# A change to a kernel

A Trainium2 kernel in raw Bass. Each change is traced through the code before it is run; then its result is given, and at the end why.

## The inputs

The reference program's inputs, by name, type and shape:

~~~text
x: float32 [4, 256, 256]
fside_BxSxS_0: float32 [4, 256, 256]
cond_512: float32 [4, 64]
L0_cond_w: float32 [256]
L0_cond_u: float32 [256]
L0_ffn_Wr: float32 [256, 8]
L0_ffn_We: float32 [8, 256, 256]
L0_ffn_be: float32 [8, 256]
L1_cond_w: float32 [256]
L1_cond_u: float32 [256]
L1_ffn_Wr: float32 [8, 256]
L1_ffn_Wg: float32 [8, 176, 256]
L1_ffn_Wu: float32 [8, 176, 256]
L1_ffn_Wd: float32 [8, 256, 176]
L2_cond_w: float32 [256]
L2_cond_u: float32 [256]
L2_ffn_gate_w: float32 [256, 8]
L2_ffn_w1: float32 [8, 256, 128]
L2_ffn_b1: float32 [8, 128]
L2_ffn_w2: float32 [8, 128, 256]
L2_ffn_b2: float32 [8, 256]
L2_ffn_shared_w1: float32 [256, 256]
L2_ffn_shared_b1: float32 [256]
L2_ffn_shared_w2: float32 [256, 256]
L2_ffn_shared_b2: float32 [256]
L3_cond_w: float32 [256]
L3_cond_u: float32 [256]
L3_ffn_gate_w: float32 [60, 256]
L3_ffn_shared_gate_w: float32 [1, 256]
L3_ffn_w13: float32 [60, 352, 256]
L3_ffn_w2: float32 [60, 256, 176]
L3_ffn_se_gate_up_w: float32 [1408, 256]
L3_ffn_se_down_w: float32 [256, 704]
~~~

## The kernel

This version passes the check below. Parts that the changes do not touch are left out, as marked.

~~~python
from contextlib import ExitStack
import numpy as np
import concourse.bass as bass
from concourse import mybir
# ... lines 5 to 10 stand in the diff
ACT = mybir.ActivationFunctionType
AX = mybir.AxisListType
B, T, C = 4, 256, 256
N = B * T
KC = C // P
TT = N // P
HALF = 512
LAYERS = 4
SEGS = KC * B
E = 8
# ... lines 21 to 25 left out
E3, K3 = 60, 4
ISH = 704
# ... lines 28 to 35 stand in the diff
            return ctx.enter_context(nc.sbuf_tensor(name, shape, dt))
        def sem(name):
            return ctx.enter_context(nc.semaphore(name))
        xT = sb("xT", [P, KC, N])
        kv = sb("kv", [P, KC, N])
# ... lines 41 to 47 stand in the diff
        yT = sb("yT", [P, KC, N])
        ident = sb("ident", [P, P])
        identb = sb("identb", [P, P], BF16)
        tri = sb("tri", [P, 3, P], BF16)
        sel = sb("sel", [P, E + CH1 + CH2 + 1, P], BF16)
        iota = sb("iota", [P, P])
        pcol = sb("pcol", [P, 1])
        scanmask1 = sb("scanmask1", [P, E * 2 * TT])
        scanmask3 = sb("scanmask3", [P, E3 * TT])
        tbl8 = sb("tbl8", [P, TT])
        wu = sb("wu", [P, 2, LAYERS, KC])
        cond = sb("cond", [P, B, 64])
        tf = sb("tf", [P, B])
        tfhalf = sb("tfhalf", [P, B])
        tfout = sb("tfout", [P, B])
        tfout8 = sb("tfout8", [P, SEGS])
# ... lines 64 to 75 stand in the diff
        biasp = sb("biasp", [P, 2, 3, C], BF16)
        biasr = sb("biasr", [P, 2, C])
# ... lines 78 to 83 left out
        gates = sb("gates", [P, TT, E + 1])
        g3 = sb("g3", [P, TT, P], BF16)
        gT = sb("gT", [P, N], BF16)
        lg = sb("lg", [P, TT, E3 + 1])
        mx = sb("mx", [P, TT, 8])
# ... lines 89 to 100 stand in the diff
        tincl = sb("tincl", [P, E3])
        tbase = sb("tbase", [P, E3])
        ones60 = sb("ones60", [P, E3])
# ... lines 104 to 119 stand in the diff
        hT3 = sb("hT3", [IH, 2, 2 * P])
        o3 = sb("o3", [P, RING, C])
# ... lines 122 to 124 left out
        w13 = [tile[:, 0:KC * 2 * I1] for tile in weights3]
        w2 = [tile[0:IH, KC * 2 * I1:KC * 2 * I1 + 2 * C] for tile in weights3]
# ... lines 127 to 135 stand in the diff
        ps_w = ctx.enter_context(nc.psum_tensor("ps_w", [P, HALF], F32))
        ps_m = ctx.enter_context(nc.psum_tensor("ps_m", [P, HALF], F32))
        ps_wb = ps_w[:, :].bitcast(BF16)
        in_cond, in_w, in_kv, in_x = sem("in_cond"), sem("in_w"), sem("in_kv"), sem("in_x")
        in_const = sem("in_const")
        tf_sum, tf_sig, tf_ready = sem("tf_sum"), sem("tf_sig"), sem("tf_ready")
# ... lines 142 to 153 stand in the diff
        class Ffn:
            def __init__(self, name, chunks):
                self.n = chunks
                self.w_in = [sem(f"{name}_w_in0"), sem(f"{name}_w_in1")]
                self.g_done = sem(f"{name}_g_done")
                self.u_done = sem(f"{name}_u_done")
                self.w_done = sem(f"{name}_w_done")
                self.g_read = sem(f"{name}_g_read")
# ... lines 162 to 168 left out
        onehots, tok_ps, tok_ready = sem("onehots"), sem("tok_ps"), sem("tok_ready")
        sgate_in, sgate_out = sem("sgate_in"), sem("sgate_out")
        w13_tile = [sem(f"w13_tile{r}") for r in range(RING)]
        w2_tile = [sem(f"w2_tile{r}") for r in range(RING)]
        x_tile = [sem(f"x_tile{r}") for r in range(RING)]
        o_tile = [sem(f"o_tile{r}") for r in range(RING)]
        tcol, xt_ps, xt_sb = sem("tcol"), sem("xt_ps"), sem("xt_sb")
        gu_ps, sg_sb, h_sb = sem("gu_ps"), sem("sg_sb"), sem("h_sb")
# ... lines 177 to 183 stand in the diff
            body(0, 0)
            body(1, 1)
            with eng.Fori(1, looped) as i:
                body(2 * i, 0)
                body(2 * i + 1, 1)
            for j in range(2 * looped, n):
# ... lines 190 to 195 stand in the diff
        @block.sync
        def _(sp):
            sp.dma_start(cond[:, :, :], t["cond"].rearrange("b d -> (b d)").partition_broadcast(P)
# ... lines 199 to 212 stand in the diff
                sp.dma_start(bias[r:r + E + 1, 1, :], t["b2"]).then_inc(bias_in, 16)
            def load_chunks(f, src, width):
                def body(j, slot):
                    if not (isinstance(j, int) and j < 2):
                        sp.wait_ge(f.h_used, 2 * j - 2)
                    sp.dma_start(wring[:, slot, 0:width],
                                 src[bass.ds(j * P, P), :]).then_inc(f.w_in[slot], 16)
# ... lines 220 to 247 left out
            with sp.Fori(0, TT) as i:
                sp.wait_ge(fin_ready, i + 1)
                sp.dma_start(t["out"][bass.ds(i * P, P), :],
                             fin[:, bass.ds(i, 1), :].rearrange("p a c -> p (a c)")).then_inc(out_done, 16)
            sp.wait_ge(out_done, 16 * TT)
        @block.tensor
        def _(pe):
# ... lines 255 to 262 stand in the diff
                last.then_inc(lg_done, 1)
            def turn_gates(l):
                pe.wait_ge(gate_split, l + 1)
                for k in range(TT):
                    last = nc.tensor.transpose(ps_wb[:, k * P:(k + 1) * P], g3[:, k, :], identb[:, :])
                last.then_inc(gT_ps, 1)
                pe.wait_ge(gT_ready, l + 1)
# ... lines 270 to 302 left out
            def gated(f, has_up, row_of, opened):
# ... lines 304 to 311 left out
                def body(j, slot):
                    for h in range(2):
# ... lines 314 to 323 left out
                        if has_up:
                            if not start:
                                pe.wait_ge(f.u_read, q)
                            for k in range(KC):
                                last = mm(ps_u[:, :], wring[:, slot, C + k * P:C + (k + 1) * P],
                                          yT[:, k, h * HALF:(h + 1) * HALF], start=(k == 0), stop=(k == KC - 1))
                            last.then_inc(f.u_done, 1)
                        spread(f, q, row_of(j), h)
                        if not start:
                            down(q - 1, j if h else j - 1, slot if h else 1 - slot, 1 - h,
                                 isinstance(q, int) and q == 2 * f.n - 1)
                n = f.n
# ... lines 336 to 345 stand in the diff
            turn_gates(2)
            add_bias(1)
            gated(f2, False, lambda j: j + (E + CH1), True)
            router(3, router3, E3 + 1)
            for k in range(TT):
                for c in range(KC):
                    last = nc.tensor.transpose(ps_acc[:, k // 4, (k % 4) * C + c * P:(k % 4) * C + (c + 1) * P],
# ... lines 353 to 368 stand in the diff
            xt_bank = [ps_acc[:, 0, 0:C], ps_acc[:, 0, HALF:HALF + C]]
            gu_bank = [ps_acc[:, 1, 0:2 * I1], ps_acc[:, 1, HALF:HALF + 2 * I1]]
# ... lines 371 to 423 left out
                for r in range(RING):
                    tile_step(RING * i + r, r, i)
# ... lines 426 to 431 stand in the diff
                if k >= 2:
                    pe.wait_ge(fin_ready, k - 1)
                for c in range(KC):
                    last = nc.tensor.transpose([ps_g, ps_u][k % 2][:, c * P:(c + 1) * P],
                                               xT[:, c, k * P:(k + 1) * P], ident[:, :])
                last.then_inc(xo_ps, 1)
# ... lines 438 to 456 stand in the diff
                for n, (c, h) in enumerate(QUARTERS):
                    if l:
                        act.wait_ge(x_upd, 4 * (l - 1) + n + 1)
                    fn(quarter(yT, c, h), quarter(xT, c, h), ACT.Sigmoid).then_inc(y_sig, 1)
            def softmax_exp(n, tile):
                act.wait_ge(exp_in, n)
                fn(tile, tile, ACT.Exp).then_inc(exp_out, 1)
            def copy_gT(l):
                act.wait_ge(gT_ps, l + 1)
                nc.scalar.copy(gT[:, :], ps_wb).then_inc(gT_ready, 1)
            def activate(f, func, bias_of, skip_u):
                def body(j, slot):
                    if bias_of:
                        nc.scalar.copy(b1_col[:, slot:slot + 1], b1[:, bass.ds(j, 1)]).then_inc(b1_ready, 1)
                    for h in range(2):
# ... lines 472 to 479 left out
                        fn(act_h[:, h, :], ps_g[:, :], func, **kw).then_inc(f.g_read, 1)
                over_pairs(act, f.n, body)
# ... lines 482 to 489 stand in the diff
            softmax_exp(3, small[:, 0, :])
            copy_gT(2)
            activate(f2, ACT.Gelu, True, True)
            input_sigmoid(3)
            for k in range(4):
                act.wait_ge(yt_ps, k + 1)
                nc.scalar.copy(y_tok[:, 2 * k:2 * k + 2, :].rearrange("p k c -> p (k c)"),
# ... lines 497 to 504 stand in the diff
            def tile_step(j, r, lap):
                static = isinstance(j, int)
# ... lines 507 to 526 left out
            act.wait_ge(tok_ready, 1)
            nc.scalar.copy(xgT[:, 0, :], xt_bank[0]).then_inc(xt_sb, 1)
# ... lines 529 to 531 left out
            with act.Fori(2, n_loop) as i:
                for r in range(RING):
# ... lines 534 to 551 stand in the diff
                if not (isinstance(j, int) and j < RING):
                    pool.wait_ge(xt_ps, j - RING + 1)
                nc.gpsimd.tensor_copy(tok_col[:, r:r + 1], tok_i[:, bass.ds(j, 1)]).then_inc(tcol, 1)
                pool.wait_ge(tcol, j + 1)
                pool.nop(nofuse=True)
                nc.gpsimd.indirect_dma_start(
                    xg[:, r, :], None, t["y_rows"],
                    bass.IndirectOffsetOnAxis(ap=tok_col[:, r:r + 1], axis=0)).then_inc(x_tile[r], 16)
# ... lines 560 to 578 left out
        def _(dve):
            v = nc.vector
            n_steps = [0]
            def link(ins):
                n_steps[0] += 1
                ins.then_inc(dve_step, 1)
                dve.wait_ge(dve_step, n_steps[0])
            def go(ins):
                n_steps[0] += 1
                ins.then_inc(dve_step, 1)
            def split(hi, mid, lo, whole, rest, done):
                link(v.tensor_copy(hi, whole))
                link(v.tensor_tensor(rest, whole, hi, ALU.subtract))
# ... lines 592 to 674 stand in the diff
                split(g3[:, :, 0:n], g3[:, :, GCOLS:GCOLS + n], g3[:, :, 2 * GCOLS:2 * GCOLS + n],
                      gates[:, :, 0:n], r1[:, :, 0:n], gate_split)
            def weigh(out, k, w, n_exp):
                return v.tensor_tensor(out, oh[:, k, :, 0:n_exp], w.unsqueeze(2).broadcast_to([P, TT, n_exp]),
                                       ALU.mult)
# ... lines 680 to 688 stand in the diff
                link(v.tensor_tensor(small[:, 3, :], small[:, 0, :], small[:, 2, :], ALU.mult))
                go(weigh(r1[:, :, 0:E], 0, small[:, 2, :], E))
# ... lines 691 to 714 stand in the diff
                    dve.wait_ge(f0.w_done, q + 1)
                    if not (isinstance(q, int) and q < 2):
                        dve.wait_ge(f0.h_used, q - 1)
# ... lines 718 to 724 stand in the diff
                    for h in range(2):
                        q = 2 * j + h
                        dve.wait_ge(f.g_read, q + 1)
                        src = act_h[:, h, :]
                        if has_up:
# ... lines 730 to 732 left out
                            v.tensor_tensor(prod_h[:, h, :], act_h[:, h, :], ps_u[:, :], ALU.mult).then_inc(f.u_read, 1)
                            dve.wait_ge(f.u_read, q + 1)
                            src = prod_h[:, h, :]
                        dve.wait_ge(f.w_done, q + 1)
                        if not (isinstance(q, int) and q < 2):
# ... lines 738 to 744 stand in the diff
                    for slot in range(2):
                        body(2 * i + slot, slot, None if l_mix is None else 2 * i + (slot - 2))
                if f.n % 2:
                    body(f.n - 1, 0, None)
# ... lines 749 to 767 stand in the diff
            link(v.tensor_scalar(cum[:, 0:n1], cum[:, 0:n1], float(CAP), None, ALU.is_le))
            for k in range(2):
                link(weigh([r1, r2][k][:, :, 0:E], k, small[:, 3 + k, :], E))
                link(v.tensor_tensor([r1, r2][k][:, :, 0:E], [r1, r2][k][:, :, 0:E],
                                     cum[:, 0:n1].rearrange("p (e k) -> p k e", e=E)[:, k * TT:(k + 1) * TT, :],
# ... lines 773 to 847 stand in the diff
                static = isinstance(j, int)
                if not static or j < MAXTILES:
# ... lines 850 to 852 left out
                    v.tensor_tensor(h3[:, r % 2, :], sg3[:, r % 2, :], gu_bank[r % 2][:, I1:2 * I1],
                                    ALU.mult).then_inc(h_sb, 1)
# ... lines 855 to 888 left out
def kernel(**inputs):
# ... lines 890 to 893 left out
    def channel_major(x):
        return np.ascontiguousarray(x.reshape(-1, KC, P).transpose(2, 1, 0))
# ... lines 896 to 912 left out
    routers = np.stack([cols(a["L0_ffn_Wr"]), cols(a["L1_ffn_Wr"].T), cols(a["L2_ffn_gate_w"])], 1)
# ... lines 914 to 920 stand in the diff
        expert = np.full(P, min(row, E))
        if E <= j < E + CH1:
            expert = (P * (j - E) + q) // I1
        for part in range(3):
            sel[part * GCOLS + expert, j, q] = 1
    n1, n3 = 2 * TT, TT
# ... lines 927 to 933 stand in the diff
        "scanmask3": np.tile((np.arange(E3 * n3) % n3 > 0).astype(f32), (P, 1)),
        "tbl8": np.tile((P * np.arange(TT)).astype(f32), (P, 1)),
# ... lines 936 to 955 left out
~~~

## The check

Each version is built for the chip and then run in the instruction-level simulator with its race detector on. The run must end, and the outputs must be finite and agree with the reference within bounds. A version can fail by a data race, a semaphore race, a deadlock, NaN or inf, wrong values, a read of memory that it has not written, or a refusal by the build. The simulator fills memory that was never written with NaN and refuses most reads of bytes that still belong to an earlier tile.

## Change 1, to the kernel above

~~~diff
--- before.py
+++ after.py
@@ -5,6 +5,7 @@
 P = 128
 F32 = mybir.dt.float32
 BF16 = mybir.dt.bfloat16
+F16 = mybir.dt.float16
 I32 = mybir.dt.int32
 U32 = mybir.dt.uint32
 ALU = mybir.AluOpType
@@ -28,8 +29,10 @@
 CH3 = -(-ISH // P)
 IH = I1 // 2
 MAXTILES = E3 + (K3 * N - E3) // P
+TILE_COLS = MAXTILES + MAXTILES % 2
 RING = 6
-M_STEPS = 11
+SUMS = 6
+QUOT = 3
 def build(nc, t):
     with ExitStack() as ctx:
         def sb(name, shape, dt=F32):
@@ -41,7 +44,6 @@
         ek = sb("ek", [P, KC, N])
         ekv = sb("ekv", [P, KC, N])
         euk = sb("euk", [P, LAYERS, KC, N])
-        cnum = sb("cnum", [P, 2, KC, N])
         ekr = sb("ekr", [P, KC, N])
         ekvr = sb("ekvr", [P, KC, N])
         mix = sb("mix", [P, KC, N])
@@ -64,12 +66,13 @@
         ew = sb("ew", [P, LAYERS, KC])
         base_decay = sb("base_decay", [P, LAYERS, KC])
         decay = sb("decay", [P, LAYERS, SEGS])
-        nf = sb("nf", [P, T])
-        nb = sb("nb", [P, T])
-        num = sb("num", [P, T])
-        df = sb("df", [P, T])
-        db = sb("db", [P, T])
-        rden = sb("rden", [P, T])
+        nf = sb("nf", [P, 2, T])
+        nb = sb("nb", [P, 2, T])
+        df = sb("df", [P, 2, T])
+        db = sb("db", [P, 2, T])
+        rden = sb("rden", [P, 2, T])
+        now_d = sb("now_d", [P, T])
+        now_n = sb("now_n", [P, T])
         routers = sb("routers", [P, 3, KC, E])
         router3 = sb("router3", [P, KC, E3 + 1])
         bias = sb("bias", [P, 2, C])
@@ -89,12 +92,15 @@
         ix = sb("ix", [P, TT, 8], U32)
         ixf = sb("ixf", [P, K3, TT])
         small = sb("small", [P, 8, TT])
-        oh = sb("oh", [P, K3, TT, E3])
-        ohb = sb("ohb", [P, 2 * TT, E], BF16)
+        sum_e = sb("sum_e", [P, TT])
+        rsum_e = sb("rsum_e", [P, TT])
+        oh = sb("oh", [P, K3, TT, E3], BF16)
+        ex = sb("ex", [P, TT, E3 + K3])
+        iota16 = sb("iota16", [P, P], F16)
+        token = sb("token", [P, TT])
+        slots4 = sb("slots4", [P, K3, TT, E3])
         r1 = sb("r1", [P, TT, E3])
         r2 = sb("r2", [P, TT, E3])
-        r3 = sb("r3", [P, TT, E3])
-        mask3 = sb("mask3", [P, TT, E3], BF16)
         tot = sb("tot", [P, E3 * TT])
         cum = sb("cum", [P, E3 * TT])
         tiles3 = sb("tiles3", [P, E3])
@@ -104,16 +110,11 @@
         te_f = sb("te_f", [P, 1])
         te_i = sb("te_i", [P, 1], I32)
         te_row = sb("te_row", [1, P], I32)
-        rank_k = sb("rank_k", [P, K3, TT])
-        base_k = sb("base_k", [P, K3, TT])
-        rank_i = sb("rank_i", [P, 3, K3 * TT], I32)
-        rank_f = sb("rank_f", [P, 3, K3 * TT])
-        slot_f = sb("slot_f", [P, K3 * TT])
+        place_i = sb("place_i", [P, 2, K3 * TT], I32)
+        place_f = sb("place_f", [P, 3, K3 * TT])
         slot_i = sb("slot_i", [P, K3 * TT], I32)
-        tok_f = sb("tok_f", [P, P])
         tok_i = sb("tok_i", [P, P], I32)
         tok_col = sb("tok_col", [P, RING], I32)
-        slot_cols = sb("slot_cols", [P, 2 * K3], I32)
         xgT = sb("xgT", [P, 2, C])
         sg3 = sb("sg3", [P, 2, I1])
         h3 = sb("h3", [P, 2, I1])
@@ -127,9 +128,9 @@
         yk = euk[:, :, :, :].rearrange("p l c (k t) -> p (l c k) t", t=C)
         fin = mix[:, :, :].rearrange("p c (k t) -> p (c k) t", t=C)
         y_tok = euk[:, 2, :, :].rearrange("p c (k t) -> p (c k) t", t=C)
-        def onehot_place(tile):
-            return tile.rearrange("p c n -> p (c n)").bitcast(BF16).rearrange("p (k m) -> p k m", m=P)
-        in_tile, of_tile, of_tile_t = onehot_place(cnum[:, 0]), onehot_place(cnum[:, 1]), onehot_place(ekr[:, :, :])
+        in_tile = (ekr[:, :, :].rearrange("p c n -> p (c n)").bitcast(F16)
+                   .rearrange("p (k m) -> p k m", m=P))
+        of_tile = sb("of_tile", [P, K3 * TT, TILE_COLS], F16)
         ps_acc = ctx.enter_context(nc.psum_tensor("ps_acc", [P, KC, N], F32))
         ps_g = ctx.enter_context(nc.psum_tensor("ps_g", [P, HALF], F32))
         ps_u = ctx.enter_context(nc.psum_tensor("ps_u", [P, HALF], F32))
@@ -142,12 +143,13 @@
         dec_act, dec_ready = sem("dec_act"), sem("dec_ready")
         kmin, ek_ready, ekv_ready, ukmin, euk_ready = (sem("kmin"), sem("ek_ready"), sem("ekv_ready"),
                                                        sem("ukmin"), sem("euk_ready"))
-        c_step, m_step = sem("c_step"), sem("m_step")
+        blank = sem("blank")
+        scan_step, sum_step, m_step = sem("scan_step"), sem("sum_step"), sem("m_step")
         b1_ready = sem("b1_ready")
         x_upd, y_sig, y_ready = sem("x_upd"), sem("y_sig"), sem("y_ready")
         lg_done = sem("lg_done")
         dve_step = sem("dve_step")
-        bias_zero, bias_in, bias_split = sem("bias_zero"), sem("bias_in"), sem("bias_split")
+        bias_in, bias_split = sem("bias_in"), sem("bias_split")
         exp_in, exp_out = sem("exp_in"), sem("exp_out")
         rank_in, rank_done = sem("rank_in"), sem("rank_done")
         gate_split, gT_ps, gT_ready = sem("gate_split"), sem("gT_ps"), sem("gT_ready")
@@ -177,7 +179,7 @@
         ht_ps, ht_sb, o_ps, o_sb = sem("ht_ps"), sem("ht_sb"), sem("o_ps"), sem("o_sb")
         yk_in = [sem(f"yk_in{r}") for r in range(8)]
         x_final, xo_ps, fin_ready, out_done = sem("x_final"), sem("xo_ps"), sem("fin_ready"), sem("out_done")
-        scol, comb_step = sem("scol"), sem("comb_step")
+        comb_step = sem("comb_step")
         block = ctx.enter_context(nc.Block())
         def over_pairs(eng, n, body, last_peeled=False):
             looped = n // 2 - (1 if last_peeled and n % 2 == 0 else 0)
@@ -190,6 +192,8 @@
                 body(j, j % 2)
         def seg(tile, s):
             return tile.rearrange("p c (b t) -> p (c b) t", t=T)[:, bass.ds(s, 1), :].rearrange("p a t -> p (a t)")
+        def by_seq(rows):
+            return rows.rearrange("p (b t) -> p b t", t=T)
         QUARTERS = [(c, h) for h in range(2) for c in range(KC)]
         def quarter(tile, c, h):
             return tile[:, c, h * HALF:(h + 1) * HALF]
@@ -199,14 +203,13 @@
                          .rearrange("p (b d) -> p b d", b=B)).then_inc(in_cond, 16)
             sp.dma_start(wu[:, :, :, :], t["wu"]).then_inc(in_w, 16)
             sp.dma_start(kv[:, :, :], t["kvT"]).then_inc(in_kv, 16)
-            sp.dma_start(ekvr[:, :, :], t["kvrT"]).then_inc(in_kv, 16)
             sp.dma_start(xT[:, :, :], t["xT"]).then_inc(in_x, 16)
             consts = [(ident, "ident"), (identb, "identb"), (tri, "tri"), (sel, "sel"), (iota, "iota"),
                       (pcol, "pcol"), (scanmask1, "scanmask1"), (scanmask3, "scanmask3"), (tbl8, "tbl8"),
                       (routers, "routers"), (router3, "router3"), (b1, "b1")]
             for tile, name in consts:
                 sp.dma_start(tile[:], t[name]).then_inc(in_const, 16)
-            sp.wait_ge(bias_zero, 1)
+            sp.wait_ge(blank, 1)
             for part in range(3):
                 r = part * GCOLS
                 sp.dma_start(bias[r:r + E, 0, :], t["be"]).then_inc(bias_in, 16)
@@ -255,8 +258,9 @@
             mm = nc.tensor.matmul
             pe.wait_ge(in_const, 16 * 12)
             def router(l, w, n):
-                pe.wait_ge(y_ready, 4 * (l + 1))
                 for k in range(TT):
+                    if k % (TT // 2) == 0:
+                        pe.wait_ge(y_ready, 4 * l + (2 if k == 0 else 4))
                     for c in range(KC):
                         last = mm(ps_m[:, k * n:(k + 1) * n], yT[:, c, k * P:(k + 1) * P], w[:, c, :],
                                   start=(c == 0), stop=(c == KC - 1))
@@ -336,10 +340,12 @@
                 over_pairs(pe, n, body, last_peeled=True)
                 down(2 * n - 1, n - 1, (n - 1) % 2, 1, True)
             router(1, routers[:, 1], E)
-            pe.wait_ge(rank_in, 1)
-            mm(ps_g[:, 0:2 * TT * E], tri[:, 0, :], ohb[:, :, :].rearrange("p k e -> p (k e)"), start=True, stop=True)
-            mm(ps_u[:, 0:2 * TT * E], tri[:, 2, :], ohb[:, :, :].rearrange("p k e -> p (k e)"),
-               start=True, stop=True).then_inc(rank_done, 1)
+            for k in range(2):
+                pe.wait_ge(rank_in, k + 1)
+                for ps, kind in ((ps_g, 0), (ps_u, 2)):
+                    last = mm(ps[:, k * TT * E:(k + 1) * TT * E], tri[:, kind, :], oh[:, k, :, 0:E],
+                              start=True, stop=True)
+            last.then_inc(rank_done, 1)
             turn_gates(1)
             gated(f1, True, lambda j: j + E, False)
             router(2, routers[:, 2], E)
@@ -353,16 +359,15 @@
                                                yT[:, c, k * P:(k + 1) * P], ident[:, :])
                 if k % 2:
                     last.then_inc(yt_ps, 1)
-            pe.wait_ge(rank_in, 2)
-            mm(ps_g[:, 0:TT * E3], tri[:, 1, :], mask3[:, :, :].rearrange("p k e -> p (k e)"), start=True, stop=True)
-            mm(ps_u[:, 0:TT * E3], tri[:, 2, :], mask3[:, :, :].rearrange("p k e -> p (k e)"),
-               start=True, stop=True).then_inc(rank_done, 1)
-            turn_gates(3)
-            pe.wait_ge(onehots, 1)
+            for k in range(K3):
+                pe.wait_ge(rank_in, 3 + k)
+                for ps, kind in ((ps_g, 1), (ps_u, 2)):
+                    last = mm(ps[:, 0:TT * E3], tri[:, kind, :], oh[:, k, :, :].rearrange("p t e -> p (t e)"),
+                              start=(k == 0), stop=(k == K3 - 1))
+            last.then_inc(rank_done, 1)
             for k in range(K3 * TT):
-                mm(ps_m[:, 0:P], in_tile[:, k, :], of_tile[:, k, :], start=(k == 0), stop=(k == K3 * TT - 1))
-            for k in range(K3 * TT):
-                last = mm(ps_m[:, P:2 * P], in_tile[:, k, :], of_tile_t[:, k, :], start=(k == 0),
+                pe.wait_ge(onehots, k + 1)
+                last = mm(ps_m[:, 0:TILE_COLS], in_tile[:, k, :], of_tile[:, k, :], start=(k == 0),
                           stop=(k == K3 * TT - 1))
             last.then_inc(tok_ps, 1)
             pe.wait_ge(tok_ready, 1)
@@ -426,6 +431,7 @@
             for j in range(RING * n_loop, MAXTILES + 2):
                 tile_step(j, j % RING, j // RING)
             pe.wait_ge(o_sb, MAXTILES)
+            turn_gates(3)
             gated(f3, True, lambda j: E + CH1 + CH2, False)
             pe.wait_ge(x_final, 4)
             for k in range(TT):
@@ -438,19 +444,22 @@
         @block.scalar
         def _(act):
             fn = nc.scalar.activation
-            act.wait_ge(in_const, 16 * 12)
+            act.wait_ge(tf_sum, 1)
+            fn(tf[:, :], tf[:, :], ACT.Sigmoid).then_inc(tf_sig, 1)
             act.wait_ge(in_w, 16)
             fn(ew[:, :, :], wu[:, 0], ACT.Exp).then_inc(dec_act, 1)
             act.wait_ge(dec_act, 1)
             fn(base_decay[:, :, :], ew[:, :, :], ACT.Exp, scale=-1.0).then_inc(dec_act, 1)
-            act.wait_ge(kmin, 2)
-            fn(ek[:, :, :], ek[:, :, :], ACT.Exp).then_inc(ek_ready, 1)
-            fn(ekr[:, :, :], ekr[:, :, :], ACT.Exp).then_inc(ek_ready, 1)
-            for l in range(LAYERS):
+            for c in range(KC):
+                act.wait_ge(kmin, c + 1)
+                fn(ek[:, c, :], ek[:, c, :], ACT.Exp).then_inc(ek_ready, 1)
+            for c in range(KC):
+                act.wait_ge(ek_ready, c + 1)
+                nc.scalar.copy(by_seq(ekr[:, c, :]), by_seq(ek[:, c, :])[:, :, ::-1]).then_inc(ek_ready, 1)
+            def exp_euk(l):
                 act.wait_ge(ukmin, l + 1)
                 fn(euk[:, l], euk[:, l], ACT.Exp).then_inc(euk_ready, 1)
-            act.wait_ge(tf_sum, 1)
-            fn(tf[:, :], tf[:, :], ACT.Sigmoid).then_inc(tf_sig, 1)
+            exp_euk(0)
             def input_sigmoid(l):
                 if l == 0:
                     act.wait_ge(in_x, 16)
@@ -482,8 +491,10 @@
             input_sigmoid(0)
             softmax_exp(1, small[:, 0, :])
             copy_gT(0)
+            for l in range(1, LAYERS):
+                exp_euk(l)
             input_sigmoid(1)
-            softmax_exp(2, lg[:, :, 0:E])
+            softmax_exp(2, ex[:, :, 0:E + 2])
             copy_gT(1)
             activate(f1, ACT.Silu, False, False)
             input_sigmoid(2)
@@ -497,8 +508,7 @@
                                ps_acc[:, k // 2, (k % 2) * HALF:(k % 2 + 1) * HALF]).then_inc(yt_sb, 1)
             act.wait_ge(sgate_in, 1)
             fn(gates[:, :, 0], small[:, 7, :], ACT.Sigmoid).then_inc(sgate_out, 1)
-            softmax_exp(4, lg[:, :, 0:E3])
-            copy_gT(3)
+            softmax_exp(4, ex[:, :, :])
             xt_bank = [ps_acc[:, 0, 0:C], ps_acc[:, 0, HALF:HALF + C]]
             gu_bank = [ps_acc[:, 1, 0:2 * I1], ps_acc[:, 1, HALF:HALF + 2 * I1]]
             o_bank = [ps_w[:, 0:C], ps_m[:, 0:C]]
@@ -534,18 +544,39 @@
                     tile_step(RING * i + r, r, i)
             for j in range(RING * n_loop, MAXTILES + 3):
                 tile_step(j, j % RING, j // RING)
+            copy_gT(3)
             activate(f3, ACT.Silu, False, False)
         @block.gpsimd
         def _(pool):
+            for tile, value in ((bias, 0.0), (g3, 0.0), (gates, 1.0), (ones60, 1.0)):
+                nc.gpsimd.memset(tile[:], value).then_inc(blank, 1)
+            def sums(l, s, par):
+                g = SEGS * l + s
+                tt = nc.gpsimd.tensor_tensor
+                if not (isinstance(g, int) and g == 0):
+                    pool.wait_ge(sum_step, SUMS * g)
+                    pool.nop(nofuse=True)
+                tt(now_d[:, :], seg(euk[:, l], s), seg(ek, s), ALU.subtract).then_inc(sum_step, 1)
+                pool.wait_ge(sum_step, SUMS * g + 1)
+                pool.nop(nofuse=True)
+                tt(now_n[:, :], now_d[:, :], seg(kv, s), ALU.mult).then_inc(sum_step, 1)
+                pool.wait_ge(scan_step, 4 * g + 2)
+                tt(nf[:, par, :], nf[:, par, :], nb[:, par, :], ALU.add).then_inc(sum_step, 1)
+                pool.wait_ge(sum_step, SUMS * g + 3)
+                tt(nf[:, par, :], nf[:, par, :], now_n[:, :], ALU.add).then_inc(sum_step, 1)
+                pool.wait_ge(scan_step, 4 * g + 4)
+                tt(df[:, par, :], df[:, par, :], db[:, par, :], ALU.add).then_inc(sum_step, 1)
+                pool.wait_ge(sum_step, SUMS * g + 5)
+                tt(df[:, par, :], df[:, par, :], now_d[:, :], ALU.add).then_inc(sum_step, 1)
+            pool.wait_ge(ek_ready, KC)
             for l in range(LAYERS):
                 pool.wait_ge(euk_ready, l + 1)
                 if l == 0:
-                    pool.wait_ge(ek_ready, 1)
-                if l >= 2:
-                    pool.wait_ge(m_step, M_STEPS * SEGS * (l - 1))
-                nc.gpsimd.tensor_tensor(euk[:, l], euk[:, l], ek[:, :, :], ALU.subtract).then_inc(c_step, 1)
-                pool.wait_ge(c_step, 2 * l + 1)
-                nc.gpsimd.tensor_tensor(cnum[:, l % 2], euk[:, l], kv[:, :, :], ALU.mult).then_inc(c_step, 1)
+                    sums(0, 0, 0)
+                    sums(0, 1, 1)
+                with pool.Fori(1 if l == 0 else 0, SEGS // 2) as i:
+                    for par in range(2):
+                        sums(l, 2 * i + par, par)
             pool.wait_ge(tok_ready, 1)
             pool.wait_ge(yt_out, 16)
             def gather(j, r):
@@ -592,83 +623,80 @@
                 link(v.tensor_copy(mid, rest))
                 link(v.tensor_tensor(rest, rest, mid, ALU.subtract))
                 v.tensor_copy(lo, rest).then_inc(done, 1)
-            dve.wait_ge(in_kv, 32)
-            v.tensor_scalar(ek[:, :, :], kv[:, :, :], 30.0, None, ALU.min).then_inc(kmin, 1)
-            v.tensor_scalar(ekr[:, :, :], ekvr[:, :, :], 30.0, None, ALU.min).then_inc(kmin, 1)
+            dve.wait_ge(in_cond, 16)
+            v.tensor_reduce(tf[:, :], cond[:, :, :], AX.X, ALU.add).then_inc(tf_sum, 1)
+            dve.wait_ge(in_kv, 16)
+            for c in range(KC):
+                v.tensor_scalar(ek[:, c, :], kv[:, c, :], 30.0, None, ALU.min).then_inc(kmin, 1)
             dve.wait_ge(in_w, 16)
-            for l in range(LAYERS):
+            def exponent(l):
                 for c in range(KC):
                     ins = v.tensor_scalar(euk[:, l, c], kv[:, c], wu[:, 1, l, c:c + 1], 30.0, ALU.add, ALU.min)
                 ins.then_inc(ukmin, 1)
-            dve.wait_ge(in_cond, 16)
-            v.tensor_reduce(tf[:, :], cond[:, :, :], AX.X, ALU.add).then_inc(tf_sum, 1)
-            go(v.memset(g3[:, :, :], 0.0))
-            go(v.memset(gates[:, :, :], 1.0))
-            go(v.memset(ones60[:, :], 1.0))
-            v.memset(bias[:, :, :], 0.0).then_inc(bias_zero, 1)
+            exponent(0)
             dve.wait_ge(tf_sig, 1)
-            link(v.tensor_scalar(tfhalf[:, :], tf[:, :], 0.5, 0.5, ALU.mult, ALU.add))
+            go(v.tensor_scalar(tfhalf[:, :], tf[:, :], 0.5, 0.5, ALU.mult, ALU.add))
             link(v.tensor_scalar(tfout[:, :], tf[:, :], 0.2, 0.8, ALU.mult, ALU.add))
             dve.wait_ge(dec_act, 2)
             for l in range(LAYERS):
                 for c in range(KC):
-                    link(v.tensor_scalar(decay[:, l, c * B:(c + 1) * B], tfhalf[:, :], base_decay[:, l, c:c + 1],
-                                         None, ALU.mult))
-            dve.wait_ge(ek_ready, 2)
-            go(v.tensor_tensor(ekv[:, :, :], ek[:, :, :], kv[:, :, :], ALU.mult))
-            link(v.tensor_tensor(ekvr[:, :, :], ekr[:, :, :], ekvr[:, :, :], ALU.mult))
-            def numerator(l, s, n):
+                    go(v.tensor_scalar(decay[:, l, c * B:(c + 1) * B], tfhalf[:, :], base_decay[:, l, c:c + 1],
+                                       None, ALU.mult))
+            for c in range(KC):
+                (go if c < KC - 1 else link)(v.tensor_copy(tfout8[:, c * B:(c + 1) * B], tfout[:, :]))
+            for c in range(KC):
+                dve.wait_ge(ek_ready, c + 1)
+                go(v.tensor_tensor(ekv[:, c, :], ek[:, c, :], kv[:, c, :], ALU.mult))
+            for c in range(KC):
+                dve.wait_ge(ek_ready, KC + c + 1)
+                (go if c < KC - 1 else link)(v.tensor_tensor(
+                    by_seq(ekvr[:, c, :]), by_seq(ekr[:, c, :]), by_seq(kv[:, c, :])[:, :, ::-1], ALU.mult))
+            def scans(l, s, par):
+                g = SEGS * l + s
+                if not (isinstance(g, int) and g < 2):
+                    dve.wait_ge(m_step, QUOT * (g - 1))
                 dec = decay[:, l, bass.ds(s, 1)].to_broadcast([P, T])
-                v.tensor_tensor_scan(nf[:, :], dec, seg(ekv, s), 0.0, ALU.mult, ALU.add).then_inc(m_step, 1)
-                v.tensor_tensor_scan(nb[:, ::-1], dec, seg(ekvr, s), 0.0, ALU.mult, ALU.add).then_inc(m_step, 1)
-                dve.wait_ge(m_step, n + 2)
-                v.tensor_tensor(nf[:, :], nf[:, :], nb[:, :], ALU.add).then_inc(m_step, 1)
-                dve.wait_ge(m_step, n + 3)
-                v.tensor_tensor(num[:, :], nf[:, :], seg(cnum[:, l % 2], s), ALU.add).then_inc(m_step, 1)
-            def denominator(l, s, n):
-                dec = decay[:, l, bass.ds(s, 1)].to_broadcast([P, T])
-                v.tensor_tensor_scan(df[:, :], dec, seg(ek, s), 0.0, ALU.mult, ALU.add).then_inc(m_step, 1)
-                v.tensor_tensor_scan(db[:, ::-1], dec, seg(ekr, s), 0.0, ALU.mult, ALU.add).then_inc(m_step, 1)
-                dve.wait_ge(m_step, n + 6)
-                v.tensor_tensor(df[:, :], df[:, :], db[:, :], ALU.add).then_inc(m_step, 1)
-                dve.wait_ge(m_step, n + 7)
-                v.tensor_tensor(df[:, :], df[:, :], seg(euk[:, l], s), ALU.add).then_inc(m_step, 1)
-                dve.wait_ge(m_step, n + 8)
-                v.tensor_scalar(df[:, :], df[:, :], 1e-8, None, ALU.max).then_inc(m_step, 1)
-                dve.wait_ge(m_step, n + 9)
-                v.reciprocal(rden[:, :], df[:, :]).then_inc(m_step, 1)
-                dve.wait_ge(m_step, n + 10)
-                v.scalar_tensor_tensor(seg(mix, s), num[:, :], tfout8[:, bass.ds(s, 1)], rden[:, :],
+                for out, src in ((nf[:, par, :], ekv), (nb[:, par, ::-1], ekvr),
+                                 (df[:, par, :], ek), (db[:, par, ::-1], ekr)):
+                    v.tensor_tensor_scan(out, dec, seg(src, s), 0.0, ALU.mult, ALU.add).then_inc(scan_step, 1)
+            def quotient(l, s, par):
+                g = SEGS * l + s
+                dve.wait_ge(sum_step, SUMS * (g + 1))
+                v.tensor_scalar(df[:, par, :], df[:, par, :], 1e-8, None, ALU.max).then_inc(m_step, 1)
+                dve.wait_ge(m_step, QUOT * g + 1)
+                v.reciprocal(rden[:, par, :], df[:, par, :]).then_inc(m_step, 1)
+                dve.wait_ge(m_step, QUOT * g + 2)
+                v.scalar_tensor_tensor(seg(mix, s), nf[:, par, :], tfout8[:, bass.ds(s, 1)], rden[:, par, :],
                                        ALU.mult, ALU.mult).then_inc(m_step, 1)
-            for c in range(KC):
-                link(v.tensor_copy(tfout8[:, c * B:(c + 1) * B], tfout[:, :]))
-            dve.wait_ge(c_step, 2)
-            with dve.Fori(0, SEGS) as s:
-                numerator(0, s, M_STEPS * s)
-                denominator(0, s, M_STEPS * s)
-            dve.wait_ge(bias_in, 16 * 6)
-            split(biasp[:, :, 0], biasp[:, :, 1], biasp[:, :, 2], bias[:, :, :], biasr[:, :, :], bias_split)
+            scans(0, 0, 0)
+            scans(0, 1, 1)
+            with dve.Fori(0, SEGS // 2 - 1) as i:
+                for par in range(2):
+                    quotient(0, 2 * i + par, par)
+                    scans(0, 2 * i + (2 + par), par)
+            for par in range(2):
+                quotient(0, SEGS - 2 + par, par)
             def input_of(l, prev):
-                if prev is not None:
-                    dve.wait_ge(prev.h_used, 2 * prev.n)
-                    for c, h in QUARTERS:
+                for n, (c, h) in enumerate(QUARTERS):
+                    if prev is not None:
+                        dve.wait_ge(prev.h_used, 2 * prev.n - 1 + h)
                         v.tensor_tensor(quarter(xT, c, h), quarter(xT, c, h), quarter(ps_acc, c, h),
                                         ALU.add).then_inc(x_upd, 1)
-                dve.wait_ge(m_step, M_STEPS * SEGS * (l + 1))
+                dve.wait_ge(m_step, QUOT * SEGS * (l + 1))
                 for n, (c, h) in enumerate(QUARTERS):
                     dve.wait_ge(y_sig, 4 * l + n + 1)
                     v.tensor_tensor(quarter(yT, c, h), quarter(yT, c, h), quarter(mix, c, h),
                                     ALU.mult).then_inc(y_ready, 1)
-            def top8(values, n_exp):
+            def top8(values):
                 for k in range(TT):
                     (go if k < TT - 1 else link)(v.max(mx[:, k, :], values[:, k, :]))
+            def top8_index(values):
                 for k in range(TT):
                     (go if k < TT - 1 else link)(v.max_index(ix[:, k, :], mx[:, k, :], values[:, k, :]))
-            def one_hots(choices, n_exp):
+            def one_hots(choices, n_exp, count):
+                link(v.tensor_copy(ixf[:, 0:choices, :], ix[:, :, 0:choices].rearrange("p t k -> p k t")))
                 for k in range(choices):
-                    (go if k < choices - 1 else link)(v.tensor_copy(ixf[:, k, :], ix[:, :, k]))
-                for k in range(choices):
-                    (go if k < choices - 1 else link)(v.tensor_tensor(
+                    count(v.tensor_tensor(
                         oh[:, k, :, 0:n_exp], iota[:, 0:n_exp].unsqueeze(1).broadcast_to([P, TT, n_exp]),
                         ixf[:, k, :].unsqueeze(2).broadcast_to([P, TT, n_exp]), ALU.is_equal))
             def split_gates(l, n):
@@ -680,9 +708,10 @@
             def route_top2(l, n_exp_round):
                 dve.wait_ge(lg_done, l + 1)
                 link(v.tensor_copy(lg[:, :, 0:E], ps_m[:, 0:TT * E].rearrange("p (k e) -> p k e", e=E)))
-                top8(lg[:, :, 0:E], E)
+                top8(lg[:, :, 0:E])
                 v.tensor_tensor(small[:, 0, :], mx[:, :, 1], mx[:, :, 0], ALU.subtract).then_inc(exp_in, 1)
-                one_hots(2, E)
+                top8_index(lg[:, :, 0:E])
+                one_hots(2, E, link)
                 dve.wait_ge(exp_out, n_exp_round)
                 link(v.tensor_scalar(small[:, 1, :], small[:, 0, :], 1.0, None, ALU.add))
                 link(v.reciprocal(small[:, 2, :], small[:, 1, :]))
@@ -691,24 +720,31 @@
                 link(weigh(r2[:, :, 0:E], 1, small[:, 3, :], E))
                 link(v.tensor_tensor(gates[:, :, 0:E], r1[:, :, 0:E], r2[:, :, 0:E], ALU.add))
                 split_gates(l, E + 1)
-            def softmax(n_exp, n_exp_round):
-                link(v.tensor_reduce(small[:, 0, :], lg[:, :, 0:n_exp], AX.X, ALU.max))
-                v.tensor_tensor(lg[:, :, 0:n_exp], lg[:, :, 0:n_exp],
-                                small[:, 0, :].unsqueeze(2).broadcast_to([P, TT, n_exp]),
-                                ALU.subtract).then_inc(exp_in, 1)
+            def softmax_in(n_exp, choices):
+                top = mx[:, :, 0:1]
+                go(v.tensor_tensor(ex[:, :, 0:n_exp], lg[:, :, 0:n_exp], top.broadcast_to([P, TT, n_exp]),
+                                   ALU.subtract))
+                v.tensor_tensor(ex[:, :, n_exp:n_exp + choices], mx[:, :, 0:choices],
+                                top.broadcast_to([P, TT, choices]), ALU.subtract).then_inc(exp_in, 1)
+            def softmax_out(n_exp, choices, first, n_exp_round):
                 dve.wait_ge(exp_out, n_exp_round)
-                link(v.tensor_reduce(small[:, 1, :], lg[:, :, 0:n_exp], AX.X, ALU.add))
-                link(v.reciprocal(small[:, 2, :], small[:, 1, :]))
-                link(v.tensor_tensor(lg[:, :, 0:n_exp], lg[:, :, 0:n_exp],
-                                     small[:, 2, :].unsqueeze(2).broadcast_to([P, TT, n_exp]), ALU.mult))
-            def mix_part(l, s, part):
-                if part == 0:
-                    numerator(l, s, M_STEPS * s + M_STEPS * SEGS * l)
-                else:
-                    denominator(l, s, M_STEPS * s + M_STEPS * SEGS * l)
+                link(v.tensor_reduce(sum_e[:, :], ex[:, :, 0:n_exp], AX.X, ALU.add))
+                link(v.reciprocal(rsum_e[:, :], sum_e[:, :]))
+                link(v.tensor_tensor(small[:, first:first + choices, :],
+                                     ex[:, :, n_exp:n_exp + choices].rearrange("p t k -> p k t"),
+                                     rsum_e[:, :].unsqueeze(1).broadcast_to([P, choices, TT]), ALU.mult))
+            def mix_part(l, s, slot, part):
+                (scans if part == 0 else quotient)(l, s, slot)
             input_of(0, None)
+            dve.wait_ge(blank, 4)
+            dve.wait_ge(in_const, 16 * 12)
+            go(v.tensor_copy(iota16[:, :], iota[:, :]))
+            link(v.tensor_scalar(token[:, :], tbl8[:, :], pcol[:, 0:1], None, ALU.add))
+            dve.wait_ge(bias_in, 16 * 6)
+            split(biasp[:, :, 0], biasp[:, :, 1], biasp[:, :, 2], bias[:, :, :], biasr[:, :, :], bias_split)
             route_top2(0, 1)
-            dve.wait_ge(c_step, 4)
+            for l in range(1, LAYERS):
+                exponent(l)
             def weigh_input(e, slot):
                 for h in range(2):
                     q = 2 * e + h
@@ -718,7 +754,7 @@
                     v.tensor_tensor(hid[:, h, :, :], yT[:, :, h * HALF:(h + 1) * HALF],
                                     ps_w[:, :].unsqueeze(1).broadcast_to([P, KC, HALF]),
                                     ALU.mult).then_inc(f0.h_ready, 1)
-                    mix_part(1, e, h)
+                    mix_part(1, e, slot, h)
             over_pairs(dve, E, weigh_input)
             def gated_units(f, has_up, l_mix):
                 def body(j, slot, mixing):
@@ -738,7 +774,7 @@
                             dve.wait_ge(f.h_used, q - 1)
                         v.tensor_tensor(hid[:, h, 0, :], src, ps_w[:, :], ALU.mult).then_inc(f.h_ready, 1)
                         if mixing is not None:
-                            mix_part(l_mix, mixing, h)
+                            mix_part(l_mix, mixing, slot, h)
                 body(0, 0, None)
                 body(1, 1, None)
                 with dve.Fori(1, f.n // 2) as i:
@@ -749,19 +785,16 @@
             input_of(1, f0)
             dve.wait_ge(lg_done, 2)
             link(v.tensor_copy(lg[:, :, 0:E], ps_m[:, 0:TT * E].rearrange("p (k e) -> p k e", e=E)))
-            softmax(E, 2)
-            top8(lg[:, :, 0:E], E)
-            one_hots(2, E)
-            v.tensor_copy(ohb[:, :, :].rearrange("p (k t) e -> p k t e", k=2),
-                          oh[:, 0:2, :, 0:E]).then_inc(rank_in, 1)
-            for k in range(2):
-                go(v.tensor_copy(small[:, 3 + k, :], mx[:, :, k]))
+            top8(lg[:, :, 0:E])
+            softmax_in(E, 2)
+            top8_index(lg[:, :, 0:E])
+            one_hots(2, E, lambda ins: ins.then_inc(rank_in, 1))
+            softmax_out(E, 2, 3, 2)
             dve.wait_ge(rank_done, 1)
             n1 = 2 * TT * E
             by_e = "p (k e) -> p e k"
             link(v.tensor_copy(tot[:, 0:n1].rearrange("p (e k) -> p e k", e=E), ps_u[:, 0:n1].rearrange(by_e, e=E)))
             link(v.tensor_tensor_scan(cum[:, 0:n1], scanmask1[:, :], tot[:, 0:n1], 0.0, ALU.mult, ALU.add))
-            link(v.tensor_tensor(cum[:, 0:n1], cum[:, 0:n1], tot[:, 0:n1], ALU.subtract))
             link(v.tensor_tensor(cum[:, 0:n1].rearrange("p (e k) -> p e k", e=E),
                                  cum[:, 0:n1].rearrange("p (e k) -> p e k", e=E),
                                  ps_g[:, 0:n1].rearrange(by_e, e=E), ALU.add))
@@ -773,75 +806,53 @@
                                      ALU.mult))
             link(v.tensor_tensor(gates[:, :, 0:E], r1[:, :, 0:E], r2[:, :, 0:E], ALU.add))
             split_gates(1, E + 1)
-            dve.wait_ge(c_step, 6)
             gated_units(f1, True, 2)
             input_of(2, f1)
             route_top2(2, 3)
-            dve.wait_ge(c_step, 8)
             gated_units(f2, False, 3)
             input_of(3, f2)
             dve.wait_ge(lg_done, 4)
             link(v.tensor_copy(lg[:, :, :], ps_m[:, 0:TT * (E3 + 1)].rearrange("p (k e) -> p k e", e=E3 + 1)))
             v.tensor_copy(small[:, 7, :], lg[:, :, E3]).then_inc(sgate_in, 1)
-            softmax(E3, 4)
-            dve.wait_ge(sgate_out, 1)
-            split_gates(3, 1)
-            top8(lg[:, :, 0:E3], E3)
-            for k in range(K3):
-                go(v.tensor_copy(small[:, k, :], mx[:, :, k]))
-            one_hots(K3, E3)
-            link(v.tensor_tensor(r1[:, :, :], oh[:, 0], oh[:, 1], ALU.add))
-            link(v.tensor_tensor(r2[:, :, :], oh[:, 2], oh[:, 3], ALU.add))
-            v.tensor_tensor(mask3[:, :, :], r1[:, :, :], r2[:, :, :], ALU.add).then_inc(rank_in, 1)
+            top8(lg[:, :, 0:E3])
+            top8_index(lg[:, :, 0:E3])
+            one_hots(K3, E3, lambda ins: ins.then_inc(rank_in, 1))
+            softmax_in(E3, K3)
             dve.wait_ge(rank_done, 2)
             link(v.tensor_copy(tot[:, :].rearrange("p (e k) -> p e k", e=E3),
                                ps_u[:, 0:TT * E3].rearrange("p (k e) -> p e k", e=E3)))
             link(v.tensor_tensor_scan(cum[:, :], scanmask3[:, :], tot[:, :], 0.0, ALU.mult, ALU.add))
             cume = cum[:, :].rearrange("p (e k) -> p e k", e=E3)
-            link(v.tensor_tensor(r3[:, :, :].rearrange("p k e -> p (k e)").rearrange("p (e k) -> p e k", e=E3),
-                                 cume[:, :, TT - 1:TT].broadcast_to([P, E3, TT]),
+            over = r1[:, :, :].rearrange("p k e -> p (k e)").rearrange("p (e k) -> p e k", e=E3)
+            link(v.tensor_tensor(over, cume[:, :, TT - 1:TT].broadcast_to([P, E3, TT]),
                                  tbl8[:, :].unsqueeze(1).broadcast_to([P, E3, TT]), ALU.is_gt))
-            link(v.tensor_reduce(tiles3[:, :], r3[:, :, :].rearrange("p k e -> p (k e)")
-                                 .rearrange("p (e k) -> p e k", e=E3), AX.X, ALU.add))
+            link(v.tensor_reduce(tiles3[:, :], over, AX.X, ALU.add))
             link(v.tensor_tensor_scan(tincl[:, :], ones60[:, :], tiles3[:, :], 0.0, ALU.mult, ALU.add))
-            link(v.tensor_tensor(tbase[:, :], tincl[:, :], tiles3[:, :], ALU.subtract))
-            link(v.tensor_scalar(r3[:, 0, :], tincl[:, :], pcol[:, 0:1], None, ALU.is_le))
-            link(v.tensor_reduce(te_f[:, :], r3[:, 0, :], AX.X, ALU.add))
+            go(v.tensor_tensor(tbase[:, :], tincl[:, :], tiles3[:, :], ALU.subtract))
+            link(v.tensor_scalar(r2[:, 0, :], tincl[:, :], pcol[:, 0:1], None, ALU.is_le))
+            link(v.tensor_reduce(te_f[:, :], r2[:, 0, :], AX.X, ALU.add))
             v.tensor_scalar(te_i[:, :], te_f[:, :], float(E3 - 1), None, ALU.min).then_inc(te_ready, 1)
-            link(v.tensor_tensor(cum[:, :], cum[:, :], tot[:, :], ALU.subtract))
-            link(v.tensor_tensor(r1[:, :, :], cum[:, :].rearrange("p (e k) -> p k e", e=E3),
+            link(v.scalar_tensor_tensor(r1[:, :, :], tbase[:, :].unsqueeze(1).broadcast_to([P, TT, E3]), float(P),
+                                        cum[:, :].rearrange("p (e k) -> p k e", e=E3), ALU.mult, ALU.add))
+            link(v.tensor_tensor(r2[:, :, :], r1[:, :, :],
                                  ps_g[:, 0:TT * E3].rearrange("p (k e) -> p k e", e=E3), ALU.add))
-            for k in range(K3):
-                link(v.tensor_tensor(r2[:, :, :], oh[:, k], r1[:, :, :], ALU.mult))
-                link(v.tensor_reduce(rank_k[:, k, :], r2[:, :, :], AX.X, ALU.add))
-                link(v.tensor_tensor(r2[:, :, :], oh[:, k], tbase[:, :].unsqueeze(1).broadcast_to([P, TT, E3]),
-                                     ALU.mult))
-                link(v.tensor_reduce(base_k[:, k, :], r2[:, :, :], AX.X, ALU.add))
-            rk = rank_k[:, :, :].rearrange("p k t -> p (k t)")
-            bk = base_k[:, :, :].rearrange("p k t -> p (k t)")
-            link(v.tensor_copy(rank_i[:, 0, :], rk))
-            go(v.tensor_scalar(rank_i[:, 1, :], rank_i[:, 0, :], 7, None, ALU.arith_shift_right))
-            link(v.tensor_scalar(rank_i[:, 2, :], rank_i[:, 0, :], P - 1, None, ALU.bitwise_and))
-            go(v.tensor_copy(rank_f[:, 1, :], rank_i[:, 1, :]))
-            link(v.tensor_copy(rank_f[:, 2, :], rank_i[:, 2, :]))
-            link(v.tensor_tensor(rank_f[:, 0, :], rank_f[:, 1, :], bk, ALU.add))
-            link(v.scalar_tensor_tensor(slot_f[:, :], rank_f[:, 0, :], float(P), rank_f[:, 2, :],
-                                        ALU.mult, ALU.add))
-            link(v.tensor_copy(slot_i[:, :], slot_f[:, :]))
-            kt = K3 * TT
-            link(v.tensor_tensor(in_tile[:, :, :], iota[:, :].unsqueeze(1).broadcast_to([P, kt, P]),
-                                 rank_f[:, 2, :].unsqueeze(2).broadcast_to([P, kt, P]), ALU.is_equal))
-            link(v.tensor_tensor(of_tile_t[:, :, :], iota[:, :].unsqueeze(1).broadcast_to([P, kt, P]),
-                                 rank_f[:, 0, :].unsqueeze(2).broadcast_to([P, kt, P]), ALU.is_equal))
-            link(v.tensor_scalar(of_tile[:, :, :], of_tile_t[:, :, :], pcol[:, 0:1], None, ALU.mult))
-            v.tensor_tensor(of_tile_t[:, :, :].rearrange("p (k t) a -> p k t a", k=K3),
-                            of_tile_t[:, :, :].rearrange("p (k t) a -> p k t a", k=K3),
-                            iota[:, 0:TT].unsqueeze(1).unsqueeze(3).broadcast_to([P, K3, TT, P]),
-                            ALU.mult).then_inc(onehots, 1)
+            link(v.tensor_tensor(slots4[:, :, :, :], oh[:, :, :, :],
+                                 r2[:, :, :].unsqueeze(1).broadcast_to([P, K3, TT, E3]), ALU.mult))
+            link(v.tensor_reduce(place_f[:, 0, :], slots4[:, :, :, :].rearrange("p k t e -> p (k t) e"),
+                                 AX.X, ALU.add))
+            link(v.tensor_copy(slot_i[:, :], place_f[:, 0, :]))
+            go(v.tensor_scalar(place_i[:, 0, :], slot_i[:, :], 7, None, ALU.arith_shift_right))
+            link(v.tensor_scalar(place_i[:, 1, :], slot_i[:, :], P - 1, None, ALU.bitwise_and))
+            link(v.tensor_copy(place_f[:, 1:3, :], place_i[:, :, :]))
+            for k in range(K3 * TT):
+                go(v.tensor_scalar(in_tile[:, k, :], iota16[:, :], place_f[:, 2, k:k + 1], None, ALU.is_equal))
+                v.tensor_scalar(of_tile[:, k, :], iota16[:, 0:TILE_COLS], place_f[:, 1, k:k + 1],
+                                token[:, k % TT:k % TT + 1], ALU.is_equal, ALU.mult).then_inc(onehots, 1)
             dve.wait_ge(tok_ps, 1)
-            link(v.tensor_copy(tok_f[:, :], ps_m[:, 0:P]))
-            link(v.scalar_tensor_tensor(tok_f[:, :], ps_m[:, P:2 * P], float(P), tok_f[:, :], ALU.mult, ALU.add))
-            v.tensor_copy(tok_i[:, :], tok_f[:, :]).then_inc(tok_ready, 1)
+            v.tensor_copy(tok_i[:, 0:TILE_COLS], ps_m[:, 0:TILE_COLS]).then_inc(tok_ready, 1)
+            softmax_out(E3, K3, 0, 4)
+            dve.wait_ge(sgate_out, 1)
+            split_gates(3, 1)
             gu_bank = [ps_acc[:, 1, 0:2 * I1], ps_acc[:, 1, HALF:HALF + 2 * I1]]
             ht_bank = [ps_g[0:IH, 0:2 * P], ps_u[0:IH, 0:2 * P]]
             def tile_step(j, r):
@@ -914,7 +925,7 @@
     router3 = np.concatenate([cols(a["L3_ffn_gate_w"].T), cols(a["L3_ffn_shared_gate_w"].T)], 2)
     f32, bf16 = np.float32, ml_dtypes.bfloat16
     q = np.arange(P)
-    tri = np.stack([q[:, None] <= q, q[:, None] < q, np.ones((P, P), bool)], 1).astype(bf16)
+    tri = np.stack([-1.0 * (q[:, None] > q), -1.0 * (q[:, None] >= q), np.ones((P, P))], 1).astype(bf16)
     rows = list(range(E)) + [0] * CH1 + list(range(CH2)) + [0]
     sel = np.zeros((P, len(rows), P), bf16)
     for j, row in enumerate(rows):
@@ -927,7 +938,6 @@
     arrays = {
         "cond": a["cond_512"], "wu": np.stack(w_u).transpose(3, 0, 1, 2),
         "kvT": channel_major(a["fside_BxSxS_0"]), "xT": channel_major(a["x"]),
-        "kvrT": channel_major(a["fside_BxSxS_0"][:, ::-1]),
         "ident": np.eye(P, dtype=f32), "identb": np.eye(P, dtype=bf16), "tri": tri, "sel": sel,
         "iota": np.tile(q.astype(f32), (P, 1)), "pcol": q.astype(f32)[:, None],
         "scanmask1": np.tile((np.arange(E * n1) % n1 > 0).astype(f32), (P, 1)),
~~~

### Trace

1. The hunks in order.
 - Names: `F16`, `TILE_COLS` = 92 (MAXTILES = 60 + 31 = 91), `SUMS`, `QUOT`.
 - Buffers: `cnum`, `num`, `r3`, `mask3`, `ohb` and the rank tiles go. `nf`/`nb`/`df`/`db`/`rden` get two slots; `ex`, `slots4`, `token`, `iota16`, `now_d`, `now_n` arrive; `oh` becomes bf16. `in_tile` is f16 over `ekr`, `of_tile` a tensor of its own.
 - Semaphores: `blank`, `scan_step`, `sum_step` replace `bias_zero` and `c_step`; `scol` goes.
 - SP: `kvrT` goes, and the bias loads wait on `blank`.
 - PE: router halves, per-choice rank matmuls, one token matmul chain, `turn_gates(3)` after the tiles.
 - ACT: no `in_const` wait, `ekr` copied reversed, later `exp_euk`, `copy_gT(3)` later.
 - Pool: memsets and `sums`.
 - DVE: `scans`/`quotient`, softmax on top values, new slot arithmetic.
 - Host: negative `tri`.

2. Startup: is there a cycle? DVE posts `tf_sum`, two `kmin` and one `ukmin`, then waits for `tf_sig`. ACT needs `tf_sum` and `in_w` before its first steps, then gives `dec_act` 2, `ek_ready` 1 to 4 and `euk_ready` 1. DVE meets `ek_ready` at 1, 2, 3, 4, and the last `ekvr` is linked, which covers every `go` before it. `by_seq(...)[:, :, ::-1]` reverses T inside each sequence, as `kvrT` did. No cycle.

3. ACT lost its `in_const` wait. Who covers `b1`? It is read in `activate(f2, ...)`, after `copy_gT(0)`, which waits on PE's `gT_ps`; PE waited for `16 * 12`. DVE waits for it again before `iota16` and `token`. Covered.

4. Blank tiles. The `bias` memset is the first of four on Pool, and `sp.wait_ge(blank, 1)` needs that one. Each Q7 core takes memsets in order and an instruction completes when all eight are done, so the first count belongs to `bias`. DVE waits for `blank` 4 before `gates`, `g3` and `ones60`.

5. Pool `sums`, g = 0. `now_d` raises `sum_step` to 1, `now_n` to 2 after a wait on 1. The `nf` add waits for `scan_step` 2 and makes 3; the next waits for 3, so `now_n` has landed, and makes 4. The `df` adds make 5 and 6 after `scan_step` 4 and `sum_step` 5. For g = 1, `now_d` waits for 6. The Trainium skill's GPSIMD page warns that consecutive Pool instructions are no barrier between cores; each dependent pair here has a wait, and all stay on their own partitions.

6. Can DVE refill a slot too early? `scans` at g = 2 needs `m_step` 3, made by `quotient` 0, which needed `sum_step` 6: Pool has finished with slot 0. Layer 0 loop, i = 0..2: quotients 0..5 and scans 2..7, then quotients 6 and 7. Middle trip, g = 8 in layer 1: wait 21, standing value 24. g = 9 waits for 24, met by quotient 8. Last, g = 31: wait 90, then `sum_step` 192 and final `m_step` 96 = 24 * 4. In `gated_units`, s = 2i + slot - 2 has the parity of `slot`, as Pool's `par` does.

7. Late `exponent(1..3)`. Quotient 8 needs Pool layer 1, hence `euk_ready` 2, hence ACT past `copy_gT(0)`. That needs `gate_split` 1, posted in `route_top2(0)` before layer 1's mixing, and `ukmin` 2, posted before `weigh_input`. No cycle. Sum: (euk - ek) * kv joins nf + nb, and euk - ek joins df + db, as before.

8. Early `x_upd`: `prev.h_used` at 2n - 1 for h = 0. Is PE still reading or writing that half? In q = 2n - 1, PE issues its up matmuls and `spread` before `down(2n-2)`, and matmuls complete in program order. What remains is `down(2n-1)` with half 1. `ps_acc` is four 2 KiB banks, one per (c, h), so DVE reads (c, 0) while PE's remaining half is (c, 1). The body of `down` is left out; its half argument `1 - h` and DVE's `h_used` reuse waits fit one count per q. ACT then overwrites only half 0 of `yT`, which odd q never reads. `router` takes tokens 0..511 after `y_ready` 4l + 2, whose first two increments are h = 0, c = 0 and 1, then waits for 4l + 4.

9. Rank matmuls. `rank_in` reaches 2 in layer 1 and 6 in layer 3; waits are 1, 2 and 3..6. Layer 1 writes columns 0..63 and 64..127 of one bank, each group started and stopped before the next; `start` clears bits, not data. Is the 3-D moving `oh[:, k, :, 0:E]` (8 by 8, step 60) legal against 64 flat output columns? Counts agree and later dimensions are plain element steps; the Trainium skill does not say whether the builder wants equal ranks. This stays a small refusal risk.

10. Signs. The old rank was cum - tot + count(k <= m); the new is cum - count(k > m), which is equal. Layer 3: cum - count(k >= m) equals cum - tot + count(k < m). Slot = 128 * tbase + rank, the same as 128 * (base + rank >> 7) + (rank & 127). `tbase` is a `go`, and the following links wait past it. `over` in `r1` is reduced under a link before `r1` is rewritten.

11. Softmax. `mx[:, :, 0]` is the maximum; `ex` holds E + 2 = 10, then 60 + 4 = 64 columns, its full width, matching ACT's slices. Layer 1 puts weights in `small` 3 and 4, read by `weigh`; layer 3 in 0..3. `exp_in` runs 1, 2, 3, 4.

12. Token table. `in_tile` needs 32 * 128 f16 = 8 KiB, exactly `ekr`, whose last scans ended before `input_of(3)`. Tokens reach 1023, exact in fp16; both pointer scalars of `of_tile` are of one dtype, fp32, as required. PE waits for `onehots` k + 1; `in_tile` k is the instruction before on DVE's strict FIFO, so could it be unfinished? ACT reads both c halves of `euk` on the last one's increment in the passing code too, and the engine executes them in order with its pipeline drained between dependent outputs; the increment belongs to the later instruction. `tok_i` is written in columns 0..91, and tiles use 0..90.

13. Late `turn_gates(3)`. It writes `ps_w`, an `o_bank`; `o_sb` at MAXTILES is waited for first. `gate_split` 4 comes before DVE's tile loop and needs `exp_out` 4 and `sgate_out`, which ACT gives before its own tile loop. `copy_gT(3)` follows ACT's tiles, matching PE.

14. Space and removed names. `cnum` frees 16384 bytes and `oh` 3840; `ohb`, `r3`, `mask3`, `tok_f` free 3648. Added: `slots4` 7680, `of_tile` 5888, `ex` 2048, mixing tiles 6144, `iota16` 256. Total falls. No printed line still uses `scol`, `c_step` or `slot_cols`.

15. Weighing. No fault is found. The riskiest new access is DVE's read of `ps_acc` half 0 during PE's last `down`, closed by `dve.wait_ge(prev.h_used, 2 * prev.n - 1 + h)` and separate banks. The slot reuse between Pool and DVE is closed by `QUOT * (g - 1)`. The residual risk is the operand shape of step 9 and the unseen body of `down`. The forecast is a pass.

Verdict before the run: it passes the check (chance of passing: 80 in 100).

### Result

The version passed the check.

## Why change 1 passed

A near version failed with a data race:

~~~text
RaceCondition: Single-core race (core 0)
READ(oh) without proper synchronization with prior op WRITE(oh) which is DVE instruction #227, but this READ is only synchronized with DVE instructions through #226.
Prior Instruction I-3363 : DVE TensorTensor wait:S[dve_step]>=71 out=[dt.bfloat16@oh_set:[[1920, 128], [60, 8], [1, 8]]] in=[dt.float32@iota_set:[[128, 128], [0, 8], [1, 8]], dt.float32@ixf_set:[[32, 128], [1, 8], [0, 8]]] op=AluOpType.is_equal  update:S[dve_step]++1
[cut]
~~~

From that version to this one:

~~~diff
--- before.py
+++ after.py
@@ -341,7 +341,7 @@
                 down(2 * n - 1, n - 1, (n - 1) % 2, 1, True)
             router(1, routers[:, 1], E)
-            pe.wait_ge(rank_in, 1)
-            for ps, kind in ((ps_g, 0), (ps_u, 2)):
-                for k in range(2):
+            for k in range(2):
+                pe.wait_ge(rank_in, k + 1)
+                for ps, kind in ((ps_g, 0), (ps_u, 2)):
                     last = mm(ps[:, k * TT * E:(k + 1) * TT * E], tri[:, kind, :], oh[:, k, :, 0:E],
                               start=True, stop=True)
@@ -361,5 +361,5 @@
                     last.then_inc(yt_ps, 1)
             for k in range(K3):
-                pe.wait_ge(rank_in, 2 + k)
+                pe.wait_ge(rank_in, 3 + k)
                 for ps, kind in ((ps_g, 1), (ps_u, 2)):
                     last = mm(ps[:, 0:TT * E3], tri[:, kind, :], oh[:, k, :, :].rearrange("p t e -> p (t e)"),
@@ -727,6 +727,4 @@
                 v.tensor_tensor(ex[:, :, n_exp:n_exp + choices], mx[:, :, 0:choices],
                                 top.broadcast_to([P, TT, choices]), ALU.subtract).then_inc(exp_in, 1)
-                go_exp = n_steps[0]
-                dve.wait_ge(dve_step, go_exp)
             def softmax_out(n_exp, choices, first, n_exp_round):
                 dve.wait_ge(exp_out, n_exp_round)
@@ -791,6 +789,5 @@
             softmax_in(E, 2)
             top8_index(lg[:, :, 0:E])
-            one_hots(2, E, go)
-            v.nop().then_inc(rank_in, 1)
+            one_hots(2, E, lambda ins: ins.then_inc(rank_in, 1))
             softmax_out(E, 2, 3, 2)
             dve.wait_ge(rank_done, 1)
~~~

The easiest place to break is the hand-over of `oh` from DVE to PE in layer 1. Here `one_hots(2, E, lambda ins: ins.then_inc(rank_in, 1))` puts the increment on each comparison that writes `oh[:, k]`. PE runs `pe.wait_ge(rank_in, k + 1)` before it reads `oh[:, k, :, 0:E]`. Layer 1 leaves `rank_in` at 2 and layer 3 raises it to 6, which fits waits 1 and 2, then `3 + k` = 3 to 6.

The near version used `go` for both comparisons and then `v.nop().then_inc(rank_in, 1)`. Its message names the write of `oh`, DVE #227, and says the read is synchronized only through #226. #227 carries `wait:S[dve_step]>=71`, so it is likely the first comparison after the linked `ixf` copy. The reader is cut; likely it is PE's rank matmul.

The deciding rule is in the Trainium skill's PSUM page and the message agrees: an increment on a nop is no completion signal, while one on the producing engine instruction fires when that instruction completes. The later DVE reads of `oh` stand behind `dve.wait_ge(rank_done, ...)`, posted by the last rank matmul.

The trace in hindsight. Step 9 came nearest: it counted `rank_in` correctly (2, then 6) but never asked which instruction carries the increment, the point on which the near version failed.

Step 6 is false in "g = 9 waits for 24, met by quotient 8": quotients 0 to 7 give 3 * 8 = 24, so quotient 7 meets it. The slot argument survives.

Step 12 is false in "its pipeline drained between dependent outputs" as a ground for visibility: the VectorE page says the DRAIN is not a data-visibility fence. The simulator accepted `onehots` on the later instruction; that settles nothing about the chip.

The pass settles step 9's doubt whether the build takes the 8 by 8 operand. Step 8 rested partly on the left-out body of `down`.

To carry over. When a change moves a cross-engine hand-over to a new semaphore, check that each increment sits on the engine instruction that writes the data or on a later engine instruction of the same engine, and not on a nop behind it with no wait or explicit drain between, then recount every later wait on that semaphore.
